# A change to a kernel

A Trainium2 kernel in Tile. Each change is traced through the code before it is run; then its result is given, and at the end why.

## The inputs

From the reference program:

~~~python
kernel_name = 'mk_seq_preln_d1_jaxref_r4_29c9e0'
_drawn_inputs = setup_inputs
def setup_inputs(seed: int=0):
    np.random.seed(seed)
    _w = jnp.asarray
    def _L0_attn_setup():
        import jax, jax.numpy as jnp
        import numpy as np
        NUM_HEADS = 16
        def _l2_normalize_complex(z):
            n = jnp.sqrt(jnp.sum(jnp.abs(z) ** 2, axis=-1, keepdims=True))
            return z / n
        key = jax.random.key(seed)
        k1, k2, k3, k4 = jax.random.split(key, 4)
        B, S, D = (4, 1024, 512)
        scale = 1.0 / np.sqrt(D)
        return {'x': jax.random.normal(k1, (B, S, D), dtype=jnp.float32), 'W_q': jax.random.normal(k2, (D, D), dtype=jnp.float32) * scale, 'W_kv': jax.random.normal(k3, (D, D), dtype=jnp.float32) * scale, 'W_o': jax.random.normal(k4, (D, D), dtype=jnp.float32) * scale}
    _L0_attn_in = _L0_attn_setup()
    def _L0_ffn_setup():
        import jax, jax.numpy as jnp
        import numpy as np
        B, S, H, I = (1, 64, 512, 1536)
        def _quantized_matmul(x, w, scale):
            wq = w.astype(jnp.float8_e4m3fn).astype(x.dtype)
            y = jnp.einsum('bsi,io->bso', x, wq)
            return y * scale
        key = jax.random.key(seed)
        ks = jax.random.split(key, 7)
        return {'x': jax.random.normal(ks[0], (B, S, H), dtype=jnp.float32), 'gate_w': jax.random.normal(ks[1], (H, I), dtype=jnp.float32) * 0.02, 'up_w': jax.random.normal(ks[2], (H, I), dtype=jnp.float32) * 0.02, 'down_w': jax.random.normal(ks[3], (I, H), dtype=jnp.float32) * 0.02, 'gate_scale': jax.random.uniform(ks[4], (I,), dtype=jnp.float32, minval=0.5, maxval=1.5), 'up_scale': jax.random.uniform(ks[5], (I,), dtype=jnp.float32, minval=0.5, maxval=1.5), 'down_scale': jax.random.uniform(ks[6], (H,), dtype=jnp.float32, minval=0.5, maxval=1.5)}
    _L0_ffn_in = _L0_ffn_setup()
    _d = {'L0_attn_x': _L0_attn_in['x'], 'L0_attn_W_q': _L0_attn_in['W_q'], 'L0_attn_W_kv': _L0_attn_in['W_kv'], 'L0_attn_W_o': _L0_attn_in['W_o'], 'L0_ffn_gate_w': _L0_ffn_in['gate_w'], 'L0_ffn_up_w': _L0_ffn_in['up_w'], 'L0_ffn_down_w': _L0_ffn_in['down_w'], 'L0_ffn_gate_scale': _L0_ffn_in['gate_scale'], 'L0_ffn_up_scale': _L0_ffn_in['up_scale'], 'L0_ffn_down_scale': _L0_ffn_in['down_scale']}
    _x0 = _d['L0_attn_x']
    _d['L0_attn_x'] = jax.random.normal(jax.random.fold_in(jax.random.key(seed), 1), (4, 512, 512), dtype=_x0.dtype)
    del _x0
    return _d
def setup_inputs(seed=0):
    import zlib
    import numpy as np
    out = dict(_drawn_inputs(seed))
    spreads = {}
    factors = {}
    for name, (base, spread) in spreads.items():
        noise = np.random.default_rng([zlib.crc32(name.encode()), seed]).standard_normal(out[name].shape)
        drawn = base * np.exp(spread * noise) if base else spread * noise
        out[name] = jnp.asarray(drawn.astype(out[name].dtype))
    for name, factor in factors.items():
        out[name] = (out[name] * factor).astype(out[name].dtype)
    return out
~~~

## The kernel

This version passes the check below.

~~~python
from contextlib import ExitStack
import concourse.bass as bass
import concourse.tile as tile
from concourse import mybir
from concourse._compat import with_exitstack
F32 = mybir.dt.float32
I32 = mybir.dt.int32
F32R = mybir.dt.float32r
AF = mybir.ActivationFunctionType
ALU = mybir.AluOpType
AX = mybir.AxisListType
PSUM = bass.MemoryType.PSUM
P = 128
HD = 32
HK = HD // 2
EPS = 1e-5
E4M3_MIN_NORMAL = 2.0**-6
E4M3_OVERFLOW = 464.0
ROUNDER = 1.5 * 2.0**20
DOWN = 2.0**-40
HUGE = 3.0e38
@with_exitstack
def tile_fft_attention_then_fp8_ffn(
    ctx: ExitStack,
    tc: tile.TileContext,
    x: bass.AP,
    w_q: bass.AP,
    w_kv: bass.AP,
    w_oT: bass.AP,
    gate_w: bass.AP,
    up_w: bass.AP,
    down_w: bass.AP,
    gate_scale: bass.AP,
    up_scale: bass.AP,
    down_scale: bass.AP,
    tables: bass.AP,
    out: bass.AP,
):
    nc = tc.nc
    B, S, D = x.shape
    FF = gate_w.shape[1]
    H = D // HD
    KC = D // P
    MC = FF // P
    TC = S // P
    NB = FF // S
    const = ctx.enter_context(tc.tile_pool(name="const", bufs=1))
    big = ctx.enter_context(tc.tile_pool(name="big", bufs=7))
    work = ctx.enter_context(tc.tile_pool(name="work", bufs=2))
    ps = ctx.enter_context(tc.tile_pool(name="ps", bufs=2, space=PSUM))
    dram = ctx.enter_context(tc.tile_pool(name="dram", bufs=1, space=bass.MemoryType.DRAM))
    chunks = [(b, c) for b in range(B) for c in range(TC)]
    N = len(chunks)
    tab = const.tile([P, 5, P], F32, name="tab")
    nc.sync.dma_start(tab, tables)
    fwd, inv, tri, ones, ident = (tab[:, i, :] for i in range(5))
    xt = {}
    def load_x(i):
        b, c = chunks[i]
        t = work.tile([P, D], F32, tag="x", name=f"x_{b}_{c}", bufs=4)
        nc.sync.dma_start(t, x[b, c * P : (c + 1) * P, :])
        xt[i] = t
    def big_tile(name, dtype=F32):
        return big.tile([P, KC, D], dtype, tag="big", name=name)
    load_x(0)
    raw = []
    for i, w in enumerate((w_q, w_kv, w_oT)):
        t = big_tile(f"raw{i}")
        (nc.scalar if i == 1 else nc.sync).dma_start(t, w.rearrange("(k p) n -> p k n", p=P))
        raw.append(t)
        if i == 1:
            load_x(1)
    gus = const.tile([P, 2, MC], F32, name="gus")
    dsc = const.tile([P, D], F32, name="dsc")
    nc.scalar.dma_start(gus[:, 0, :], gate_scale)
    nc.scalar.dma_start(gus[:, 1, :], up_scale)
    nc.scalar.dma_start(dsc, down_scale.partition_broadcast(P))
    nhalf = const.tile([P, 2 * H], F32, name="nhalf")
    nc.gpsimd.memset(nhalf, -0.5)
    tri_r = const.tile([P, P], F32R, name="tri_r")
    ones_r = const.tile([P, P], F32R, name="ones_r")
    nc.vector.tensor_copy(tri_r, tri)
    nc.vector.tensor_copy(ones_r, ones)
    wg = const.tile([P, KC, FF], F32R, name="wg")
    wu = const.tile([P, KC, FF], F32R, name="wu")
    wd = const.tile([P, MC, D], F32R, name="wd")
    y_all = dram.tile([B, TC, P, D], F32, name="y_all")
    wq = big_tile("wq")
    wkv = big_tile("wkv")
    wo = big_tile("wo")
    for w, r in ((wq, raw[0]), (wkv, raw[1])):
        for i in range(KC):
            pw = ps.tile([P, D], F32, tag="acc", name="pw", bufs=4)
            for j in range(KC):
                nc.tensor.matmul(
                    pw[:, j * P : (j + 1) * P],
                    lhsT=r[:, j, i * P : (i + 1) * P],
                    rhs=fwd,
                    start=True,
                    stop=True,
                )
            nc.scalar.copy(w[:, i, :], pw)
    def fold_wo():
        for j in range(KC):
            pw = ps.tile([P, D], F32, tag="acc", name="pw", bufs=4)
            nc.tensor.matmul(pw, lhsT=inv, rhs=raw[2][:, j, :], start=True, stop=True)
            nc.scalar.copy(wo[:, j, :], pw)
    QN = 1024
    def load_block(w, n):
        t = big_tile("rawf")
        if w is down_w:
            src = w[n * KC * P : (n + 1) * KC * P, :]
        else:
            src = w[:, n * D : (n + 1) * D]
        nc.sync.dma_start(t, src.rearrange("(k p) n -> p k n", p=P))
        return t
    def quantize(dst, w):
        h = QN // D
        a, m = (work.tile([P, h, D], F32, tag="qt", name=f"qt{i}", bufs=3) for i in range(2))
        nc.scalar.activation(a, w, AF.Abs, scale=DOWN)
        nc.vector.tensor_scalar(
            m.bitcast(I32), a.bitcast(I32), 0x7F800000, None, ALU.bitwise_and
        )
        nc.gpsimd.tensor_scalar(a, a, -E4M3_OVERFLOW * DOWN, HUGE, ALU.add, ALU.mult)
        nc.vector.scalar_tensor_tensor(m, a, E4M3_MIN_NORMAL * DOWN, m, ALU.max, ALU.max)
        nc.vector.scalar_tensor_tensor(a, m, ROUNDER / DOWN, w, ALU.mult, ALU.add)
        nc.vector.scalar_tensor_tensor(dst, m, -ROUNDER / DOWN, a, ALU.mult, ALU.add)
    def quantizing():
        h = QN // D
        for n in range(NB):
            for dst, src in ((wg, gate_w), (wu, up_w), (wd, down_w)):
                t = load_block(src, n)
                for k in range(0, KC, h):
                    if src is down_w:
                        to = dst[:, n * KC + k : n * KC + k + h, :]
                    else:
                        to = dst[:, k : k + h, n * D : (n + 1) * D]
                    quantize(to, t[:, k : k + h, :])
                    yield
    def norm_transpose(src, name):
        st = work.tile([P, 6], F32, tag="st6", name=f"st_{name}")
        nc.vector.bn_stats(st, src)
        mv = work.tile([P, 2], F32, tag="mv", name=f"mv_{name}")
        nc.vector.bn_aggr(mv, st)
        rstd = work.tile([P, 1], F32, tag="rstd", name=f"rstd_{name}")
        nc.gpsimd.tensor_scalar(rstd, mv[:, 1:2], EPS, None, ALU.add)
        nc.gpsimd.tensor_tensor(rstd, rstd, nhalf[:, 0:1], ALU.pow)
        xn = work.tile([P, D], F32, tag="xn", name=f"xn_{name}")
        nc.vector.tensor_scalar(xn, src, mv[:, 0:1], rstd, ALU.subtract, ALU.mult)
        return transpose(xn, name)
    def transpose(src, name):
        pt = ps.tile([P, KC, P], F32, tag="tp", name=f"pt_{name}")
        for k in range(KC):
            nc.tensor.transpose(pt[:, k, :], src[:, k * P : (k + 1) * P], ident)
        return pt
    def heads(t):
        return t.rearrange("p (h f) -> p h f", f=HD)
    def halves(v, hi, lo):
        nc.scalar.copy(hi, v)
        nc.vector.tensor_tensor(lo, v, hi.bitcast(F32), ALU.subtract)
    qns, kns, qvs = {}, {}, {}
    def spectra(i):
        b, c = chunks[i]
        nm = f"{b}_{c}"
        if i + 2 < N:
            load_x(i + 2)
        xnT = work.tile([P, KC, P], F32, tag="T", name=f"xnT_{nm}", bufs=3)
        nc.scalar.copy(xnT, norm_transpose(xt[i], f"a{nm}"))
        spec = []
        ss = work.tile([P, 2, H], F32, tag="ss", name=f"ss_{nm}")
        for j, w in enumerate((wq, wkv)):
            pq = ps.tile([P, D], F32, tag="acc", name=f"pq{j}_{nm}", bufs=4)
            for k in range(KC):
                nc.tensor.matmul(
                    pq, lhsT=xnT[:, k, :], rhs=w[:, k, :], start=k == 0, stop=k == KC - 1
                )
            sq = work.tile([P, D], F32, tag="tmp", name=f"sq{j}_{nm}")
            nc.scalar.activation(sq, pq, AF.Square)
            nc.vector.tensor_reduce(ss[:, j, :], heads(sq), AX.X, ALU.add)
            spec.append(pq)
        rn = work.tile([P, 2, H], F32, tag="rn", name=f"rn_{nm}")
        nc.gpsimd.tensor_tensor(
            rn.rearrange("p a h -> p (a h)"),
            ss.rearrange("p a h -> p (a h)"),
            nhalf,
            ALU.pow,
        )
        qn = work.tile([P, D], F32, tag="qn", name=f"qn_{nm}")
        kn = work.tile([P, D], F32, tag="kn", name=f"kn_{nm}")
        for j, t in ((1, kn), (0, qn)):
            nc.vector.tensor_tensor(
                heads(t),
                heads(spec[j]),
                rn[:, j, :].unsqueeze(2).to_broadcast([P, H, HD]),
                ALU.mult,
            )
        kh = work.tile([P, D], F32R, tag="kh", name=f"kh_{nm}")
        kl = work.tile([P, D], F32R, tag="kl", name=f"kl_{nm}")
        halves(kn, kh, kl)
        qns[i] = qn
        kns[i] = (kn, kh, kl)
    before = {}
    def products(i):
        b, c = chunks[i]
        nm = f"{b}_{c}"
        cum = ps.tile([P, D], F32, tag="b", name=f"cum_{nm}")
        parts = [(tri_r, v) for v in kns[i][1:]]
        if c > 0:
            parts = [(ones_r, v) for v in before[i][1:]] + parts
        for n, (w, v) in enumerate(parts):
            nc.tensor.matmul(cum, lhsT=w, rhs=v, start=n == 0, stop=n == len(parts) - 1)
        if c == 0:
            before[i + 1] = kns[i]
        elif c + 1 < TC:
            s = work.tile([P, D], F32, tag="ksum", name=f"ksum_{nm}")
            nc.gpsimd.tensor_tensor(s, before[i][0], kns[i][0], ALU.add)
            sh = work.tile([P, D], F32R, tag="sh", name=f"sh_{nm}")
            sl = work.tile([P, D], F32R, tag="sl", name=f"sl_{nm}")
            halves(s, sh, sl)
            before[i + 1] = (s, sh, sl)
        qn = qns.pop(i)
        qv = work.tile([P, D], F32, tag="qv", name=f"qv_{nm}")
        cross = work.tile([P, D], F32, tag="tmp", name=f"cross_{nm}")
        qh, ch, vh, xh = heads(qn), heads(cum), heads(qv), heads(cross)
        nc.vector.tensor_tensor(qv, qn, cum, ALU.mult)
        nc.vector.tensor_tensor(xh[:, :, :HK], qh[:, :, :HK], ch[:, :, HK:], ALU.mult)
        nc.vector.tensor_tensor(xh[:, :, HK:], qh[:, :, HK:], ch[:, :, :HK], ALU.mult)
        nc.gpsimd.tensor_tensor(
            vh[:, :, 1:HK], vh[:, :, 1:HK], vh[:, :, HK + 1 :], ALU.subtract
        )
        nc.gpsimd.tensor_tensor(
            vh[:, :, HK + 1 :], xh[:, :, 1:HK], xh[:, :, HK + 1 :], ALU.add
        )
        qvs[i] = qv
    def project(i):
        b, c = chunks[i]
        nm = f"{b}_{c}"
        qvT = work.tile([P, KC, P], F32, tag="T", name=f"qvT_{nm}", bufs=3)
        nc.scalar.copy(qvT, transpose(qvs.pop(i), f"v{nm}"))
        po = ps.tile([P, D], F32, tag="b", name=f"po_{nm}")
        for k in range(KC):
            nc.tensor.matmul(
                po, lhsT=qvT[:, k, :], rhs=wo[:, k, :], start=k == 0, stop=k == KC - 1
            )
        y = work.tile([P, D], F32, tag="y", name=f"y_{nm}")
        nc.vector.tensor_tensor(y, po, xt.pop(i), ALU.add)
        nc.sync.dma_start(y_all[b, c], y)
    ys, yhs, yls = {}, {}, {}
    def load_y(b):
        ys[b] = big_tile(f"ys_{b}")
        nc.sync.dma_start(ys[b], y_all[b].rearrange("c p d -> p c d"))
    def norm_y(b, c):
        if c == 0:
            yhs[b] = big_tile(f"yh_{b}", F32R)
            yls[b] = big_tile(f"yl_{b}", F32R)
        pt = norm_transpose(ys[b][:, c, :], f"f{b}_{c}")
        s = slice(c * P, (c + 1) * P)
        halves(pt, yhs[b][:, :, s], yls[b][:, :, s])
    def ffn(b, between):
        yh, yl = yhs.pop(b), yls.pop(b)
        y = ys.pop(b)
        fused = {}
        pd = []
        for m in range(MC + 1):
            if m < MC:
                pgu = []
                for j, w in enumerate((wg, wu)):
                    p = ps.tile([P, S], F32, tag="b", name=f"gu{j}_{b}_{m}")
                    for k in range(KC):
                        for v in (yh, yl):
                            nc.tensor.matmul(
                                p,
                                lhsT=w[:, k, m * P : (m + 1) * P],
                                rhs=v[:, k, :],
                                start=k == 0 and v is yh,
                                stop=k == KC - 1 and v is yl,
                            )
                    pgu.append(p)
                g = work.tile([P, S], F32, tag="tmp", name=f"g_{b}_{m}")
                nc.scalar.activation(g, pgu[0], AF.Silu, scale=gus[:, 0, m : m + 1])
                f = work.tile([P, S], F32, tag="qn", name=f"f_{b}_{m}")
                nc.vector.scalar_tensor_tensor(
                    f, pgu[1], gus[:, 1, m : m + 1], g, ALU.mult, ALU.mult
                )
                fh = work.tile([P, S], F32R, tag="kh", name=f"fh_{b}_{m}")
                fl = work.tile([P, S], F32R, tag="kl", name=f"fl_{b}_{m}")
                halves(f, fh, fl)
                fused[m] = (fh, fl)
            if m > 0:
                for c in range(TC):
                    if m == 1:
                        pd.append(ps.tile([P, D], F32, tag="acc", name=f"pd_{b}_{c}", bufs=4))
                    for v in fused[m - 1]:
                        nc.tensor.matmul(
                            pd[c],
                            lhsT=v[:, c * P : (c + 1) * P],
                            rhs=wd[:, m - 1, :],
                            start=m == 1 and v is fused[m - 1][0],
                            stop=m == MC and v is fused[m - 1][1],
                        )
            between(m)
        for c in range(TC):
            o = work.tile([P, D], F32, tag="qv", name=f"o_{b}_{c}")
            nc.vector.tensor_tensor(o, pd[c], dsc, ALU.mult)
            nc.gpsimd.tensor_tensor(o, o, y[:, c, :], ALU.add)
            nc.sync.dma_start(out[b, c * P : (c + 1) * P, :], o)
    quants = quantizing()
    for i in range(N + 2):
        if i < N:
            spectra(i)
        if i == 0:
            fold_wo()
        if i >= 2:
            project(i - 2)
        if 1 <= i <= N:
            products(i - 1)
        next(quants, None)
        if i == N - 3:
            load_y(0)
        if i >= N - 2:
            norm_y(0, i - N + 2)
    for _ in quants:
        pass
    for b in range(B):
        def between(m, b=b):
            if b + 1 < B:
                if m == 2:
                    load_y(b + 1)
                if m >= MC - TC:
                    if m - MC + TC < TC:
                        norm_y(b + 1, m - MC + TC)
        ffn(b, between)
def _tables():
    import numpy as np
    n = np.arange(HD)[:, None]
    k = np.arange(1, HK)[None, :]
    a = 2.0 * np.pi * ((n * k) % HD) / HD
    one, alt = np.ones((HD, 1)), 1.0 - 2.0 * (n % 2)
    rt = 1.0 / np.sqrt(HD)
    fwd = np.concatenate([one * rt, np.cos(a) / 4, alt * rt, np.sin(a) / 4], axis=1)
    inv = np.concatenate([one, np.cos(a), alt, np.sin(a)], axis=1) / HD
    t = np.zeros((P, 5, P), np.float32)
    t[:, 0] = np.kron(np.eye(P // HD), fwd)
    t[:, 1] = np.kron(np.eye(P // HD), inv)
    t[:, 2] = np.triu(np.ones((P, P)))
    t[:, 3] = 1.0
    t[:, 4] = np.eye(P)
    return t
def kernel(**inputs):
    import numpy as np
    import concourse.bacc as bacc
    from concourse.bass_utils import run_bass_kernel_spmd
    def chunked(v):
        return np.ascontiguousarray(np.asarray(v).reshape(-1, P).T)
    given = {k: np.asarray(v) for k, v in inputs.items()}
    sent = {
        "x": given["L0_attn_x"],
        "w_q": given["L0_attn_W_q"],
        "w_kv": given["L0_attn_W_kv"],
        "w_oT": given["L0_attn_W_o"].T,
        "gate_w": given["L0_ffn_gate_w"],
        "up_w": given["L0_ffn_up_w"],
        "down_w": given["L0_ffn_down_w"],
        "gate_scale": chunked(given["L0_ffn_gate_scale"]),
        "up_scale": chunked(given["L0_ffn_up_scale"]),
        "down_scale": given["L0_ffn_down_scale"],
        "tables": _tables(),
    }
    nc = bacc.Bacc("TRN2", target_bir_lowering=False, num_devices=1)
    arrays, args = {}, []
    for name, a in sent.items():
        a = np.ascontiguousarray(a)
        arrays[f"in_{name}"] = a
        args.append(
            nc.dram_tensor(f"in_{name}", a.shape, mybir.dt.from_np(a.dtype), kind="ExternalInput").ap()
        )
    args.append(nc.dram_tensor("out_0", given["L0_attn_x"].shape, F32, kind="ExternalOutput").ap())
    with tile.TileContext(nc) as tc:
        tile_fft_attention_then_fp8_ffn(tc, *args)
    r = run_bass_kernel_spmd(nc, [arrays], core_ids=[0])
    return r.results[0]["out_0"]
~~~

## The check

Each version is built for the chip and then run in the instruction-level simulator with its race detector on. The run must end, and the outputs must be finite and agree with the reference within bounds. A version can fail by a data race, a semaphore race, a deadlock, NaN or inf, wrong values, a read of memory that it has not written, or a refusal by the build. The simulator fills memory that was never written with NaN and refuses most reads of bytes that still belong to an earlier tile. Tile gives a tile its slot at its first write; tiles of one tag take their slots in the order in which the code first writes them, while other ready work may be reordered; a deadlock over slots is found when the kernel is built.

## Change 1, to the kernel above

~~~diff
--- before.py
+++ after.py
@@ -44,8 +44,9 @@
     MC = FF // P
     TC = S // P
     NB = FF // S
+    ctx.enter_context(tc.manual_schedule())
     const = ctx.enter_context(tc.tile_pool(name="const", bufs=1))
-    big = ctx.enter_context(tc.tile_pool(name="big", bufs=7))
+    big = ctx.enter_context(tc.tile_pool(name="big", bufs=6))
     work = ctx.enter_context(tc.tile_pool(name="work", bufs=2))
     ps = ctx.enter_context(tc.tile_pool(name="ps", bufs=2, space=PSUM))
     dram = ctx.enter_context(tc.tile_pool(name="dram", bufs=1, space=bass.MemoryType.DRAM))
@@ -57,7 +58,7 @@
     xt = {}
     def load_x(i):
         b, c = chunks[i]
-        t = work.tile([P, D], F32, tag="x", name=f"x_{b}_{c}", bufs=4)
+        t = work.tile([P, D], F32, tag="x", name=f"x_{b}_{c}", bufs=6)
         nc.sync.dma_start(t, x[b, c * P : (c + 1) * P, :])
         xt[i] = t
     def big_tile(name, dtype=F32):
@@ -66,10 +67,10 @@
     raw = []
     for i, w in enumerate((w_q, w_kv, w_oT)):
         t = big_tile(f"raw{i}")
-        (nc.scalar if i == 1 else nc.sync).dma_start(t, w.rearrange("(k p) n -> p k n", p=P))
+        nc.sync.dma_start(t, w.rearrange("(k p) n -> p k n", p=P))
         raw.append(t)
-        if i == 1:
-            load_x(1)
+        if i < 2:
+            load_x(i + 1)
     gus = const.tile([P, 2, MC], F32, name="gus")
     dsc = const.tile([P, D], F32, name="dsc")
     nc.scalar.dma_start(gus[:, 0, :], gate_scale)
@@ -88,7 +89,7 @@
     wq = big_tile("wq")
     wkv = big_tile("wkv")
     wo = big_tile("wo")
-    for w, r in ((wq, raw[0]), (wkv, raw[1])):
+    def fold_in(w, r):
         for i in range(KC):
             pw = ps.tile([P, D], F32, tag="acc", name="pw", bufs=4)
             for j in range(KC):
@@ -100,54 +101,77 @@
                     stop=True,
                 )
             nc.scalar.copy(w[:, i, :], pw)
-    def fold_wo():
+    def fold_out(w, r):
         for j in range(KC):
             pw = ps.tile([P, D], F32, tag="acc", name="pw", bufs=4)
-            nc.tensor.matmul(pw, lhsT=inv, rhs=raw[2][:, j, :], start=True, stop=True)
-            nc.scalar.copy(wo[:, j, :], pw)
+            nc.tensor.matmul(pw, lhsT=inv, rhs=r[:, j, :], start=True, stop=True)
+            nc.scalar.copy(w[:, j, :], pw)
     QN = 1024
-    def load_block(w, n):
-        t = big_tile("rawf")
-        if w is down_w:
-            src = w[n * KC * P : (n + 1) * KC * P, :]
-        else:
-            src = w[:, n * D : (n + 1) * D]
-        nc.sync.dma_start(t, src.rearrange("(k p) n -> p k n", p=P))
-        return t
-    def quantize(dst, w):
-        h = QN // D
-        a, m = (work.tile([P, h, D], F32, tag="qt", name=f"qt{i}", bufs=3) for i in range(2))
+    QH = QN // D
+    units = []
+    for n in range(NB):
+        for dst, src in ((wg, gate_w), (wu, up_w), (wd, down_w)):
+            for k in range(0, KC, QH):
+                if src is down_w:
+                    to = dst[:, n * KC + k : n * KC + k + QH, :]
+                else:
+                    to = dst[:, k : k + QH, n * D : (n + 1) * D]
+                units.append((to, src, n, k))
+    staged = {}
+    quant = {}
+    def load_unit(u):
+        _, src, n, k = units[u]
+        if k == 0:
+            t = big_tile("rawf")
+            if src is down_w:
+                rows = src[n * KC * P : (n + 1) * KC * P, :]
+            else:
+                rows = src[:, n * D : (n + 1) * D]
+            nc.sync.dma_start(t, rows.rearrange("(k p) n -> p k n", p=P))
+            staged[u] = staged[u + 1] = t
+    def quant_abs(u):
+        if u >= len(units):
+            return
+        k = units[u][3]
+        w = staged[u][:, k : k + QH, :]
+        a = work.tile([P, QH, D], F32, tag="qa", name=f"qa_{u}")
         nc.scalar.activation(a, w, AF.Abs, scale=DOWN)
+        quant[u] = (w, a)
+    def quant_step(u):
+        if u not in quant:
+            return
+        w, a = quant[u]
+        m = work.tile([P, QH, D], F32, tag="qm", name=f"qm_{u}", bufs=1)
         nc.vector.tensor_scalar(
             m.bitcast(I32), a.bitcast(I32), 0x7F800000, None, ALU.bitwise_and
         )
         nc.gpsimd.tensor_scalar(a, a, -E4M3_OVERFLOW * DOWN, HUGE, ALU.add, ALU.mult)
-        nc.vector.scalar_tensor_tensor(m, a, E4M3_MIN_NORMAL * DOWN, m, ALU.max, ALU.max)
-        nc.vector.scalar_tensor_tensor(a, m, ROUNDER / DOWN, w, ALU.mult, ALU.add)
-        nc.vector.scalar_tensor_tensor(dst, m, -ROUNDER / DOWN, a, ALU.mult, ALU.add)
-    def quantizing():
-        h = QN // D
-        for n in range(NB):
-            for dst, src in ((wg, gate_w), (wu, up_w), (wd, down_w)):
-                t = load_block(src, n)
-                for k in range(0, KC, h):
-                    if src is down_w:
-                        to = dst[:, n * KC + k : n * KC + k + h, :]
-                    else:
-                        to = dst[:, k : k + h, n * D : (n + 1) * D]
-                    quantize(to, t[:, k : k + h, :])
-                    yield
-    def norm_transpose(src, name):
+        quant[u] = (w, a, m)
+    def quant_floor(u):
+        if u in quant:
+            _, a, m = quant[u]
+            nc.vector.scalar_tensor_tensor(m, a, E4M3_MIN_NORMAL * DOWN, m, ALU.max, ALU.max)
+    def quant_round(u):
+        if u in quant:
+            w, a, m = quant.pop(u)
+            nc.vector.scalar_tensor_tensor(a, m, ROUNDER / DOWN, w, ALU.mult, ALU.add)
+            nc.vector.scalar_tensor_tensor(
+                units[u][0], m, -ROUNDER / DOWN, a, ALU.mult, ALU.add
+            )
+    def stats(src, name):
         st = work.tile([P, 6], F32, tag="st6", name=f"st_{name}")
         nc.vector.bn_stats(st, src)
-        mv = work.tile([P, 2], F32, tag="mv", name=f"mv_{name}")
+        mv = work.tile([P, 2], F32, tag="mv", name=f"mv_{name}", bufs=3)
         nc.vector.bn_aggr(mv, st)
-        rstd = work.tile([P, 1], F32, tag="rstd", name=f"rstd_{name}")
+        rstd = work.tile([P, 1], F32, tag="rstd", name=f"rstd_{name}", bufs=3)
         nc.gpsimd.tensor_scalar(rstd, mv[:, 1:2], EPS, None, ALU.add)
         nc.gpsimd.tensor_tensor(rstd, rstd, nhalf[:, 0:1], ALU.pow)
+        return mv, rstd
+    def normed(src, mv_rstd, name):
+        mv, rstd = mv_rstd
         xn = work.tile([P, D], F32, tag="xn", name=f"xn_{name}")
         nc.vector.tensor_scalar(xn, src, mv[:, 0:1], rstd, ALU.subtract, ALU.mult)
-        return transpose(xn, name)
+        return xn
     def transpose(src, name):
         pt = ps.tile([P, KC, P], F32, tag="tp", name=f"pt_{name}")
         for k in range(KC):
@@ -155,72 +179,89 @@
         return pt
     def heads(t):
         return t.rearrange("p (h f) -> p h f", f=HD)
-    def halves(v, hi, lo):
-        nc.scalar.copy(hi, v)
-        nc.vector.tensor_tensor(lo, v, hi.bitcast(F32), ALU.subtract)
-    qns, kns, qvs = {}, {}, {}
-    def spectra(i):
-        b, c = chunks[i]
-        nm = f"{b}_{c}"
-        if i + 2 < N:
-            load_x(i + 2)
-        xnT = work.tile([P, KC, P], F32, tag="T", name=f"xnT_{nm}", bufs=3)
-        nc.scalar.copy(xnT, norm_transpose(xt[i], f"a{nm}"))
-        spec = []
-        ss = work.tile([P, 2, H], F32, tag="ss", name=f"ss_{nm}")
-        for j, w in enumerate((wq, wkv)):
-            pq = ps.tile([P, D], F32, tag="acc", name=f"pq{j}_{nm}", bufs=4)
-            for k in range(KC):
-                nc.tensor.matmul(
-                    pq, lhsT=xnT[:, k, :], rhs=w[:, k, :], start=k == 0, stop=k == KC - 1
-                )
-            sq = work.tile([P, D], F32, tag="tmp", name=f"sq{j}_{nm}")
-            nc.scalar.activation(sq, pq, AF.Square)
-            nc.vector.tensor_reduce(ss[:, j, :], heads(sq), AX.X, ALU.add)
-            spec.append(pq)
-        rn = work.tile([P, 2, H], F32, tag="rn", name=f"rn_{nm}")
+    st_x, xns, xnTs, pqs, sss, rns, qns, kns, sums, cums, qvs, qvTs, pos = (
+        {} for _ in range(13)
+    )
+    def nm(i):
+        return "%d_%d" % chunks[i]
+    def x_stats(i):
+        st_x[i] = stats(xt[i], f"a{nm(i)}")
+    def x_norm(i):
+        xns[i] = normed(xt[i], st_x.pop(i), f"a{nm(i)}")
+    def x_transpose(i):
+        pt = transpose(xns.pop(i), f"a{nm(i)}")
+        xnTs[i] = work.tile([P, KC, P], F32, tag="T", name=f"xnT_{nm(i)}", bufs=3)
+        nc.scalar.copy(xnTs[i], pt)
+    def spectrum(i, j):
+        if j == 0:
+            pqs[i] = []
+            sss[i] = work.tile([P, 2, H], F32, tag="ss", name=f"ss_{nm(i)}")
+        pq = ps.tile([P, D], F32, tag="acc", name=f"pq{j}_{nm(i)}", bufs=4)
+        w = (wq, wkv)[j]
+        for k in range(KC):
+            nc.tensor.matmul(
+                pq, lhsT=xnTs[i][:, k, :], rhs=w[:, k, :], start=k == 0, stop=k == KC - 1
+            )
+        pqs[i].append(pq)
+    def squares(i, j):
+        sq = work.tile([P, D], F32, tag="tmp", name=f"sq{j}_{nm(i)}", bufs=3)
+        nc.scalar.activation(sq, pqs[i][j], AF.Square)
+        nc.vector.tensor_reduce(sss[i][:, j, :], heads(sq), AX.X, ALU.add)
+    def norms(i):
+        rns[i] = work.tile([P, 2, H], F32, tag="rn", name=f"rn_{nm(i)}")
         nc.gpsimd.tensor_tensor(
-            rn.rearrange("p a h -> p (a h)"),
-            ss.rearrange("p a h -> p (a h)"),
+            rns[i].rearrange("p a h -> p (a h)"),
+            sss.pop(i).rearrange("p a h -> p (a h)"),
             nhalf,
             ALU.pow,
         )
-        qn = work.tile([P, D], F32, tag="qn", name=f"qn_{nm}")
-        kn = work.tile([P, D], F32, tag="kn", name=f"kn_{nm}")
-        for j, t in ((1, kn), (0, qn)):
-            nc.vector.tensor_tensor(
-                heads(t),
-                heads(spec[j]),
-                rn[:, j, :].unsqueeze(2).to_broadcast([P, H, HD]),
-                ALU.mult,
-            )
-        kh = work.tile([P, D], F32R, tag="kh", name=f"kh_{nm}")
-        kl = work.tile([P, D], F32R, tag="kl", name=f"kl_{nm}")
-        halves(kn, kh, kl)
-        qns[i] = qn
+    def scaled(i, j, t):
+        nc.vector.tensor_tensor(
+            heads(t),
+            heads(pqs[i][j]),
+            rns[i][:, j, :].unsqueeze(2).to_broadcast([P, H, HD]),
+            ALU.mult,
+        )
+    def k_scaled(i):
+        kn = work.tile([P, D], F32, tag="kn", name=f"kn_{nm(i)}", bufs=3)
+        scaled(i, 1, kn)
+        kh = work.tile([P, D], F32R, tag="kh", name=f"kh_{nm(i)}", bufs=3)
+        kl = work.tile([P, D], F32R, tag="kl", name=f"kl_{nm(i)}", bufs=3)
+        nc.scalar.copy(kh, kn)
         kns[i] = (kn, kh, kl)
-    before = {}
-    def products(i):
-        b, c = chunks[i]
-        nm = f"{b}_{c}"
-        cum = ps.tile([P, D], F32, tag="b", name=f"cum_{nm}")
+    def k_low(i):
+        kn, kh, kl = kns[i]
+        nc.vector.tensor_tensor(kl, kn, kh.bitcast(F32), ALU.subtract)
+    def q_scaled(i):
+        qns[i] = work.tile([P, D], F32, tag="qn", name=f"qn_{nm(i)}")
+        scaled(i, 0, qns[i])
+    def k_sum(i):
+        c = chunks[i][1]
+        if c == 0:
+            sums[i + 1] = kns[i]
+        elif c + 1 < TC:
+            s = work.tile([P, D], F32, tag="ksum", name=f"ksum_{nm(i)}")
+            nc.gpsimd.tensor_tensor(s, sums[i][0], kns[i][0], ALU.add)
+            sh = work.tile([P, D], F32R, tag="sh", name=f"sh_{nm(i)}")
+            sl = work.tile([P, D], F32R, tag="sl", name=f"sl_{nm(i)}")
+            nc.scalar.copy(sh, s)
+            sums[i + 1] = (s, sh, sl)
+    def k_sum_low(i):
+        if 0 < chunks[i][1] < TC - 1:
+            s, sh, sl = sums[i + 1]
+            nc.vector.tensor_tensor(sl, s, sh.bitcast(F32), ALU.subtract)
+    def running(i):
+        cum = ps.tile([P, D], F32, tag="b", name=f"cum_{nm(i)}")
         parts = [(tri_r, v) for v in kns[i][1:]]
-        if c > 0:
-            parts = [(ones_r, v) for v in before[i][1:]] + parts
+        if chunks[i][1] > 0:
+            parts = [(ones_r, v) for v in sums[i][1:]] + parts
         for n, (w, v) in enumerate(parts):
             nc.tensor.matmul(cum, lhsT=w, rhs=v, start=n == 0, stop=n == len(parts) - 1)
-        if c == 0:
-            before[i + 1] = kns[i]
-        elif c + 1 < TC:
-            s = work.tile([P, D], F32, tag="ksum", name=f"ksum_{nm}")
-            nc.gpsimd.tensor_tensor(s, before[i][0], kns[i][0], ALU.add)
-            sh = work.tile([P, D], F32R, tag="sh", name=f"sh_{nm}")
-            sl = work.tile([P, D], F32R, tag="sl", name=f"sl_{nm}")
-            halves(s, sh, sl)
-            before[i + 1] = (s, sh, sl)
-        qn = qns.pop(i)
-        qv = work.tile([P, D], F32, tag="qv", name=f"qv_{nm}")
-        cross = work.tile([P, D], F32, tag="tmp", name=f"cross_{nm}")
+        cums[i] = cum
+    def products(i):
+        qn, cum = qns.pop(i), cums.pop(i)
+        qv = work.tile([P, D], F32, tag="qv", name=f"qv_{nm(i)}")
+        cross = work.tile([P, D], F32, tag="tmp", name=f"cross_{nm(i)}", bufs=3)
         qh, ch, vh, xh = heads(qn), heads(cum), heads(qv), heads(cross)
         nc.vector.tensor_tensor(qv, qn, cum, ALU.mult)
         nc.vector.tensor_tensor(xh[:, :, :HK], qh[:, :, :HK], ch[:, :, HK:], ALU.mult)
@@ -232,30 +273,40 @@
             vh[:, :, HK + 1 :], xh[:, :, 1:HK], xh[:, :, HK + 1 :], ALU.add
         )
         qvs[i] = qv
+    def v_transpose(i):
+        pt = transpose(qvs.pop(i), f"v{nm(i)}")
+        qvTs[i] = work.tile([P, KC, P], F32, tag="T", name=f"qvT_{nm(i)}", bufs=3)
+        nc.scalar.copy(qvTs[i], pt)
     def project(i):
-        b, c = chunks[i]
-        nm = f"{b}_{c}"
-        qvT = work.tile([P, KC, P], F32, tag="T", name=f"qvT_{nm}", bufs=3)
-        nc.scalar.copy(qvT, transpose(qvs.pop(i), f"v{nm}"))
-        po = ps.tile([P, D], F32, tag="b", name=f"po_{nm}")
+        po = ps.tile([P, D], F32, tag="b", name=f"po_{nm(i)}")
+        qvT = qvTs.pop(i)
         for k in range(KC):
             nc.tensor.matmul(
                 po, lhsT=qvT[:, k, :], rhs=wo[:, k, :], start=k == 0, stop=k == KC - 1
             )
-        y = work.tile([P, D], F32, tag="y", name=f"y_{nm}")
-        nc.vector.tensor_tensor(y, po, xt.pop(i), ALU.add)
+        pos[i] = po
+    def finish(i):
+        b, c = chunks[i]
+        y = xt.pop(i)
+        nc.vector.tensor_tensor(y, pos.pop(i), y, ALU.add)
         nc.sync.dma_start(y_all[b, c], y)
-    ys, yhs, yls = {}, {}, {}
+    ys, yhs, yls, st_y = {}, {}, {}, {}
     def load_y(b):
         ys[b] = big_tile(f"ys_{b}")
         nc.sync.dma_start(ys[b], y_all[b].rearrange("c p d -> p c d"))
-    def norm_y(b, c):
+    def y_stats(b, c):
+        st_y[b, c] = stats(ys[b][:, c, :], f"f{b}_{c}")
+    def y_norm(b, c):
         if c == 0:
             yhs[b] = big_tile(f"yh_{b}", F32R)
             yls[b] = big_tile(f"yl_{b}", F32R)
-        pt = norm_transpose(ys[b][:, c, :], f"f{b}_{c}")
+        xns["y", b, c] = normed(ys[b][:, c, :], st_y.pop((b, c)), f"f{b}_{c}")
+    def y_transpose(b, c):
+        pt = transpose(xns.pop(("y", b, c)), f"f{b}_{c}")
         s = slice(c * P, (c + 1) * P)
-        halves(pt, yhs[b][:, :, s], yls[b][:, :, s])
+        hi, lo = yhs[b][:, :, s], yls[b][:, :, s]
+        nc.scalar.copy(hi, pt)
+        nc.vector.tensor_tensor(lo, pt, hi.bitcast(F32), ALU.subtract)
     def ffn(b, between):
         yh, yl = yhs.pop(b), yls.pop(b)
         y = ys.pop(b)
@@ -276,15 +327,17 @@
                                 stop=k == KC - 1 and v is yl,
                             )
                     pgu.append(p)
-                g = work.tile([P, S], F32, tag="tmp", name=f"g_{b}_{m}")
+                g = work.tile([P, S], F32, tag="tmp", name=f"g_{b}_{m}", bufs=3)
                 nc.scalar.activation(g, pgu[0], AF.Silu, scale=gus[:, 0, m : m + 1])
                 f = work.tile([P, S], F32, tag="qn", name=f"f_{b}_{m}")
                 nc.vector.scalar_tensor_tensor(
                     f, pgu[1], gus[:, 1, m : m + 1], g, ALU.mult, ALU.mult
                 )
-                fh = work.tile([P, S], F32R, tag="kh", name=f"fh_{b}_{m}")
-                fl = work.tile([P, S], F32R, tag="kl", name=f"fl_{b}_{m}")
-                halves(f, fh, fl)
+                fh = work.tile([P, S], F32R, tag="kh", name=f"fh_{b}_{m}", bufs=3)
+                fl = work.tile([P, S], F32R, tag="kl", name=f"fl_{b}_{m}", bufs=3)
+                nc.scalar.copy(fh, f)
+                between(m, 0)
+                nc.vector.tensor_tensor(fl, f, fh.bitcast(F32), ALU.subtract)
                 fused[m] = (fh, fl)
             if m > 0:
                 for c in range(TC):
@@ -298,37 +351,89 @@
                             start=m == 1 and v is fused[m - 1][0],
                             stop=m == MC and v is fused[m - 1][1],
                         )
-            between(m)
+            between(m, 1)
         for c in range(TC):
             o = work.tile([P, D], F32, tag="qv", name=f"o_{b}_{c}")
             nc.vector.tensor_tensor(o, pd[c], dsc, ALU.mult)
             nc.gpsimd.tensor_tensor(o, o, y[:, c, :], ALU.add)
             nc.sync.dma_start(out[b, c * P : (c + 1) * P, :], o)
-    quants = quantizing()
-    for i in range(N + 2):
-        if i < N:
-            spectra(i)
+    U1 = 12
+    def at(f, i, *more):
+        if 0 <= i < N:
+            f(i, *more)
+    for i in range(2):
+        x_stats(i)
+        x_norm(i)
+    x_transpose(0)
+    fold_in(wq, raw[0])
+    fold_in(wkv, raw[1])
+    for i in range(N + 3):
+        u = i - 1
+        at(spectrum, i, 0)
         if i == 0:
-            fold_wo()
-        if i >= 2:
-            project(i - 2)
-        if 1 <= i <= N:
-            products(i - 1)
-        next(quants, None)
+            fold_out(wo, raw[2])
+        at(load_x, i + 3)
+        if i < U1:
+            load_unit(i)
+        at(x_stats, i + 2)
         if i == N - 3:
             load_y(0)
-        if i >= N - 2:
-            norm_y(0, i - N + 2)
-    for _ in quants:
-        pass
+        yc = i - (N - 2)
+        if 0 <= yc < TC:
+            y_stats(0, yc)
+        at(finish, i - 3)
+        at(k_scaled, i - 1)
+        at(k_sum, i - 1)
+        at(q_scaled, i - 1)
+        at(k_low, i - 1)
+        if u < U1:
+            quant_step(u)
+        at(squares, i, 0)
+        at(spectrum, i, 1)
+        at(k_sum_low, i - 1)
+        if u < U1:
+            quant_floor(u)
+        at(squares, i, 1)
+        at(norms, i)
+        at(v_transpose, i - 2)
+        at(x_norm, i + 2)
+        if 0 <= yc < TC:
+            y_norm(0, yc)
+        at(running, i - 1)
+        at(products, i - 1)
+        at(project, i - 2)
+        at(x_transpose, i + 1)
+        if 0 <= yc < TC:
+            y_transpose(0, yc)
+        if u < U1:
+            quant_round(u)
+        if u + 1 < U1:
+            quant_abs(u + 1)
     for b in range(B):
-        def between(m, b=b):
+        def between(m, part, b=b):
+            if b == 0:
+                u = U1 + m
+                if part == 0 and u < len(units):
+                    if m == 0:
+                        load_unit(u)
+                        quant_abs(u)
+                    quant_step(u)
+                    quant_floor(u)
+                elif part == 1 and u < len(units):
+                    if u + 1 < len(units):
+                        load_unit(u + 1)
+                        quant_abs(u + 1)
+                    quant_round(u)
             if b + 1 < B:
-                if m == 2:
+                c = m - (MC - TC)
+                if m == MC - TC - 2 and part == 0:
                     load_y(b + 1)
-                if m >= MC - TC:
-                    if m - MC + TC < TC:
-                        norm_y(b + 1, m - MC + TC)
+                if 0 <= c < TC:
+                    if part == 0:
+                        y_stats(b + 1, c)
+                    else:
+                        y_norm(b + 1, c)
+                        y_transpose(b + 1, c)
         ffn(b, between)
 def _tables():
     import numpy as np
~~~

### Trace

1. The hunks in order:
 - `manual_schedule()` is entered.
 - `big` goes from 7 to 6 slots, tag `x` from 4 to 6.
 - Weight DMAs all move to `nc.sync`, with `load_x(1)` and `load_x(2)` between them.
 - Folding becomes `fold_in` and `fold_out`.
 - Quantizing is split into `load_unit`, `quant_abs`, `quant_step`, `quant_floor`, `quant_round`, with tags `qa` (2) and `qm` (1).
 - The norm is split into `stats`, `normed`, `transpose`, with `mv` and `rstd` at 3.
 - Attention is split into small stages; `kn`, `kh`, `kl`, `tmp` go to 3.
 - Tag `y` disappears and `finish` writes in place into the x tile.
 - `ffn` calls `between` twice per m below MC, and once at m = MC.
 - The driver loop becomes `range(N + 3)`, with all stages interleaved.

2. Sizes: B=4, S=512, D=512, so KC=4, TC=4, N=16, MC=12, NB=3. `units` has 3·3·2 = 18 entries, matching `U1 = 12` plus 6 in `ffn(0)`.

3. SBUF per partition.
 - Const: 2560 + 96 + 2048 + 128 + 512 + 512 + 3·24576 = 79584.
 - Big: 6·8192 = 49152.
 - Work: x 12288, qa 8192, qm 4096, xn 4096, T 6144, tmp 6144, kn/kh/kl 18432, qn 4096, ksum/sh/sl 12288, qv 4096, ss and rn 512, statistics about 256; together 80640.
 - The sum is 209376 against about 208 KiB = 212992, as the Trainium skill's SBUF page gives it. It fits by about 3.5 KiB.

4. PSUM: `acc` 4, `tp` 2, `b` 2 make 8 banks. In trip i, `spectrum(i, 0)` holds one `acc` bank beside two of chunk i-1. Those two are last read by `k_scaled(i-1)` and `q_scaled(i-1)`, before `spectrum(i, 1)`. For `b`, `finish(i-3)` reads the old `po` before `running(i-1)` writes and `project(i-2)` follows. Two banks suffice.

5. Does `big` at 6 close on itself? First writes are raw0, raw1, raw2, wq, wkv, wo, six slots. `load_unit(0)` in trip 0 comes after `fold_in(wq, raw[0])`, so raw0 is finished. Later `rawf` tiles rotate over three slots, since `quant_round(u)` of the odd unit ends each one's life. `load_y(0)` in trip 13 and yh/yl in trip 14 follow `quant_round(11)` in trip 12. In `ffn(0)`, ys, yh, yl plus three `rawf` make six; rounding of unit 17 is at m=5 and `load_y(1)` at m=6. No inversion here.

6. Tag `x`, six slots. Before the loop: `load_x(0)`, then `if i < 2: load_x(i + 1)` gives x0, x1, x2. Trip 0 executes `at(load_x, i + 3)` for x3, trip 1 for x4, trip 2 for x5. All six slots are taken.

7. Who ends x0? `finish(0)`: `y = xt.pop(i)`, then `nc.vector.tensor_tensor(y, pos.pop(i), y, ALU.add)` and `nc.sync.dma_start(y_all[b, c], y)`. It is called as `at(finish, i - 3)`, first in trip 3. No earlier line ends x0, because the residual add needs its data.

8. Order within trip 3: `at(load_x, i + 3)` is `load_x(6)`, the seventh tile of the tag. Then come `load_unit(3)`, `x_stats(5)`, and only then `finish(0)`. Alive at `load_x(6)` are x0 to x5. The new tile needs the slot of x0, and x0's last two accesses stand later in the code.

9. Could the scheduler lift `finish(0)` over `load_x(6)`? Without fixed order, other ready work may be moved. The added line `ctx.enter_context(tc.manual_schedule())` by its name keeps the written order; its definition is not printed. In that order the load and the store of `finish(0)` also share `nc.sync`. The load at the head waits for the slot, and the release of the slot needs a store queued behind it. `project(0)` ran in trip 2, so the data for `finish(0)` exist; only the place in the order blocks it. A cycle of this kind is found when the kernel is built.

10. Is the inversion accidental to trip 3? In trip i the live tiles at the load are i-3 to i+2, six, plus the new i+3: seven against six, through trip 12. The old version added x into a separate `y` tile and kept only four alive. No count rescues the new one.

11. Other tags, briefly. `xn` (2): at `x_norm(i+2)` only xn(i+1) is alive, and at trip 14 `y_norm(0,0)` joins xn(15). `qa` (2): in `ffn(0)` part 1, `quant_abs(u + 1)` comes before `quant_round(u)`, two alive. `qm` (1): step, floor and round of one unit precede the next step. `T` (3): xnT(i), qvT(i-2), xnT(i+1). `kn` (3): kns[c=0] also serves as `sums[i + 1]`, ending one trip later, so two or three are alive.

12. Values: units 12 to 17 fill the n=2 blocks by m=5, while `wg` columns 1024 onward are first read at m=8 and `wd` chunk 8 at m=9. `y_all[0]` is complete in trip 6, ahead of `load_y(0)`. In `finish`, output and second input are the same elements of one tile, read and written at the same indices. The gpsimd operands are all SBUF. Nothing here yields wrong numbers.

13. Weighing: the one fault is the slot cycle on tag `x` at `load_x(6)`, certain if code order is kept. The remaining doubt is whether `manual_schedule` leaves freedom to hoist `finish(0)`. The forecast is a deadlock over slots, reported at build.

Verdict before the run: it deadlocks (chance of passing: 7 in 100).

### Result

The version deadlocked.

~~~text
DeadlockException: Deadlock detected!
Tile x_1_2_383 (needed by I-384, InstDMACopy from kernel.py::62) is waiting for a slot of tag 'x' of pool 'work' (bufs=6); all of that tag's slots are held by x_0_0_73, x_0_1_77, x_0_2_81, x_0_3_194, x_1_0_235, x_1_1_298.
If the tiles on a line above must be live at the same time, raise bufs= for their tag or give some of them another tag.
  line 483, in kernel: with tile.TileContext(nc) as tc:
~~~

## Trying a fix

Step 8 found this fault. Tile x_1_2_383 is the seventh tile, x6; x_0_0_73 through x_1_1_298 are x0 to x5, filling bufs=6. The repair must place x0's final store before that request. Moving load_x below finish does so without another 2048 bytes per partition.

~~~diff
--- before.py
+++ after.py
@@ -373,5 +373,4 @@
         if i == 0:
             fold_out(wo, raw[2])
-        at(load_x, i + 3)
         if i < U1:
             load_unit(i)
@@ -383,4 +382,5 @@
             y_stats(0, yc)
         at(finish, i - 3)
+        at(load_x, i + 3)
         at(k_scaled, i - 1)
         at(k_sum, i - 1)
~~~

In trip 3, finish(0) now issues the last accesses of x0 before load_x(6), so six slots serve every trip. Tile x5, needed by x_stats(5), was loaded in trip 2. The remaining counts recount within their slots: big reaches six, acc four, kn three, and SBUF is unchanged. The chief risk is a synchronization fault that the build deadlock hid, since this version has not yet reached the simulator. Chance of passing: 86 in 100.

The patched version passed the check.

The pass confirms that six slots suffice once the load follows `finish(i - 3)`; the patched version was not run on a chip. The patch gives up the prefetch's place at the head of the trip: `load_x(i + 3)` now queues on `nc.sync` behind that store. In the forecast, "kn three" is false: at most two `kn` tiles are live, in three slots. Its "must place" is too strong: by the count a seventh slot would have served too.

## Why change 1 failed

The rule that decides the case: where written order is kept on a queue and all slots of a tag are held, the last use of at least one of the tiles that hold them must neither be queued behind the first write of the next tile nor wait on work queued behind it. That a tile takes its slot at its first write, and that a slot deadlock is found at build, comes from the check's description.

Before the change the load also stood ahead of the oldest tile's last use, but that use was a VectorE add, not a store queued behind the load, and the scheduler could reorder ready work. `tc.manual_schedule()` likely took that freedom away; its definition is not printed.

On a chip. The build stops while the instructions are being ordered, so no program exists and nothing reaches a chip.

The trace in hindsight. The forecast was right, and by the true cause. Steps 6 to 8 decided it.

Step 10 is false in "kept only four alive". In the old trip 2, `load_x(4)` in `spectra(2)` stood before `project(0)`, so in written order x0 to x3 plus x4 made five against four slots. Not the count let that kernel pass: the load could wait for x0's last use, the VectorE add of `project(0)` into a separate `y` tile, which was not queued behind it. Its "No count rescues the new one" is false too if it means a slot count: seven slots would hold the seven tiles, and by the sizes of step 3 they would come to 211424 bytes of about 208 KiB.

Step 11 is false in "two or three are alive" for `kn`: at most two are, the current one and a c=0 tile kept as `sums[i + 1]`. Its list for `T` is false too if it means tiles alive at once: in written order `spectrum(i, 1)` ends xnT(i) before qvT(i-2) is first written, and `project(i - 2)` ends that one before xnT(i+1).

Step 1 is false in "Weight DMAs all move to `nc.sync`": only the one of `w_kv` moves, and the others were already there.

Step 9 rested on a guess about the unprinted `manual_schedule`. The result settles its doubt: `finish(0)` was not lifted over the load.

To carry over. When a change fixes the schedule to code order, recount each tag at every first write in that order, including tags that earlier passed with one tile too many; a prefetch placed before the last use of the oldest tile on the same queue needs one more slot than the same prefetch placed after it.
